# A change to a kernel

A Trainium2 kernel in raw Bass. Each change is traced through the code before it is run; then its result is given, and at the end why.

## The inputs

The reference program's inputs, by name, type and shape:

~~~text
L0_attn_x: float32 [8, 256, 128]
L0_attn_Wqkv: float32 [128, 384]
L0_attn_bqkv: float32 [384]
L0_attn_Wout: float32 [128, 128]
L0_attn_bout: float32 [128]
L0_attn_omega: float32 [2, 16, 8, 32]
L0_attn_quad_nodes: float32 [2]
L0_attn_quad_weights: float32 [2]
L0_ffn_wqkv: float32 [2, 128, 1536]
L0_ffn_q_scale: float32 [2, 64]
L0_ffn_k_scale: float32 [2, 64]
L0_ffn_wo: float32 [2, 512, 128]
L0_ffn_ln_g: float32 [2, 128]
L0_ffn_ln_b: float32 [2, 128]
L0_ffn_w1: float32 [2, 128, 682]
L0_ffn_b1: float32 [2, 682]
L0_ffn_w2: float32 [2, 341, 128]
L0_ffn_b2: float32 [2, 128]
~~~

## The kernel

This version passes the check below. Parts that the changes do not touch are left out, as marked.

~~~python
from contextlib import ExitStack
import concourse.bass as bass
import numpy as np
from concourse import mybir
P = 128
F32 = mybir.dt.float32
BF16 = mybir.dt.bfloat16
ALU = mybir.AluOpType
ACT = mybir.ActivationFunctionType
AXX = mybir.AxisListType.X
BATCH, SEQ, CH = 8, 256, 128
TILES = BATCH * SEQ // P
UPS = SEQ // P
DEPTH = 2
# ... lines 15 to 17 left out
QUAD = 32
GROUPS = A_HEADS // (P // QUAD)
HALF = P // 2
CLIP = 20.0
HEADS, DIM, WIN = 8, 64, 64
INNER = HEADS * DIM
HP = HEADS // 2
QK_SCALE = -8.0
KEYS = 2 * WIN
VCOL = DIM + 1
MASKED = 1e30
HID = CH * 4 * 2 // 3
HCH = -(-HID // P)
HLAST = HID - (HCH - 1) * P
EPS = 1e-5
def shape_constants():
    half = np.arange(0, DIM, 2, dtype=np.float32)
# ... lines 35 to 40 left out
    cos, sin = np.cos(freqs), np.sin(freqs)
    cos, sin = np.concatenate([cos, cos], 1), np.concatenate([-sin, sin], 1)
# ... lines 43 to 45 left out
    rot = rot.reshape(2, UPS, P, 2, DIM).transpose(0, 2, 1, 3, 4).astype(np.float32)
    q = np.arange(WIN)[:, None] + WIN
    k = np.arange(KEYS)[None, :]
    seen = (k <= q) & (q <= k + WIN)
# ... lines 50 to 56 stand in the diff
    node = ((s[:, None] // A_M) % A_R == np.arange(A_R)[None, :]).astype(np.float32)
    return {
        "c_rot_cos": np.ascontiguousarray(rot[0]), "c_rot_sin": np.ascontiguousarray(rot[1]),
        "c_masks": masks.astype(np.float32), "c_ident": np.eye(P, dtype=np.float32),
        "c_causal": causal, "c_owner": owner, "c_node": node,
    }
def build(nc, x, Wqkv, bqkv, Wout, bout, omega, nodes, weights, wqkv, q_scale, k_scale, wo, ln_g, ln_b,
          w1, b1, w2, b2, c_rot_cos, c_rot_sin, c_masks, c_ident, c_causal, c_owner, c_node, out):
    with ExitStack() as ctx:
        def sb(name, shape, dt=F32):
            return ctx.enter_context(nc.sbuf_tensor(name, shape, dt))
        def sem(name):
            return ctx.enter_context(nc.semaphore(name))
        x1 = sb("x1", [P, TILES, CH])
        xc = sb("xc", [P, TILES, CH])
        ident = sb("ident", [P, P])
        ident_bf = sb("ident_bf", [P, P], BF16)
        causal = sb("causal", [P, P])
        owner = sb("owner", [P, A_HEADS])
# ... lines 76 to 83 stand in the diff
        a_bout = sb("a_bout", [P, CH])
        omega_rows = sb("omega_rows", [P, A_R, A_M])
        omega_pad = sb("omega_pad", [P, A_HEADS, A_FEAT])
# ... lines 87 to 113 left out
        a_oT2 = sb("a_oT2", [P, SEQ])
        a_y = sb("a_y", [P, UPS, CH])
        b_wqkv = sb("b_wqkv", [P, 3 * INNER])
        b_wo = sb("b_wo", [P, HP, CH])
# ... lines 118 to 125 stand in the diff
        b_qk_rot = sb("b_qk_rot", [P, 2 * INNER])
# ... lines 127 to 133 stand in the diff
        b_p = sb("b_p", [P, HEADS, KEYS])
        b_pT = sb("b_pT", [P, HEADS, P])
        b_rs = sb("b_rs", [P, HEADS])
        b_o = sb("b_o", [P, HEADS, DIM])
        b_oT = sb("b_oT", [P, HP, P])
        c_w1 = sb("c_w1", [P, 2, HCH * P])
        c_w2 = sb("c_w2", [P, HCH, CH])
        c_b1 = sb("c_b1", [P, 2, HCH])
# ... lines 142 to 156 left out
        wide = [ctx.enter_context(nc.psum_tensor(f"wide{i}", [P, 1024], F32)) for i in range(3)]
        bank = [ctx.enter_context(nc.psum_tensor(f"bank{i}", [P, 512], F32)) for i in range(2)]
# ... lines 159 to 174 left out
        masks_ready = sem("masks_ready")
# ... lines 176 to 205 left out
        ay_ps = sem("ay_ps")
        ay_sb = sem("ay_sb")
        xc_ready = sem("xc_ready")
# ... lines 209 to 230 stand in the diff
        pT_sb = sem("pT_sb")
        o_ps = sem("o_ps")
        o_ready = sem("o_ready")
        oT_ps = sem("oT_ps")
        oT_sb = sem("oT_sb")
        wo_ps = sem("wo_ps")
        attn_added = sem("attn_added")
# ... lines 238 to 241 left out
        fT_sb = sem("fT_sb")
# ... lines 243 to 264 left out
        PARTS = 4
        STEPS_B = TILES
        STEPS_C = BATCH
        block = ctx.enter_context(nc.Block())
        def xt(buf, b, u=0, n=1):
            return buf[:, bass.ds(b * UPS + u, n), :]
        def flat(t):
            return t.rearrange("p a c -> p (a c)")
        def one(buf, b, u):
            return flat(xt(buf, b, u))
        @block.sync
        def _(sp):
# ... lines 277 to 293 left out
            for l in range(DEPTH):
# ... lines 295 to 305 left out
                for g in range(2):
                    sp.dma_start(c_w1[:, g, 0:HID], w1[l][:, g * HID:(g + 1) * HID]).then_inc(ffn_w_loaded, 16)
                    for c in range(HCH):
                        n = P if c < HCH - 1 else HLAST
                        at = g * HID + c * P
# ... lines 311 to 318 left out
            for f in range(PARTS):
                here = slice(f * TILES // PARTS, (f + 1) * TILES // PARTS)
# ... lines 321 to 324 left out
        def _(pool):
            G = nc.gpsimd
# ... lines 327 to 329 left out
            def inverse_root(out, x):
                shape = list(out.shape)
                G.tensor_tensor(x, x, power[:, 2:3].broadcast_to(shape), ALU.add)
                pool.drain()
                return G.tensor_tensor(out, x, power[:, 0:1].broadcast_to(shape), ALU.pow)
            def copied(out, x, b):
                if isinstance(b, int):
                    return G.tensor_tensor(out, x, power[:, 3:4].unsqueeze(2).broadcast_to(list(out.shape)), ALU.add)
                return G.tensor_copy(out, x)
            def inverse_norm(out, x):
                G.tensor_tensor(out, x, power[:, 0:1].broadcast_to(list(out.shape)), ALU.pow)
                pool.drain()
                return G.tensor_scalar(out, out, 1e12, None, ALU.min)
            def a_rstds(i, g):
                pool.wait_ge(a_var[i], g + 1)
                at = i * (1 + g % 2)
                inverse_root(rstd[:, at], st2[:, at, :, 1]).then_inc(a_rstd[i], 1)
# ... lines 347 to 355 left out
            x_rstds(0, slice(0, UPS))
            G.memset(a_vz[:], 0.0).then_inc(a_zeroed, 1)
            pool.wait_ge(a_zeroed, 1)
            G.memset(a_vz[:, :, :, :, A_DIM:A_DIM + 1].rearrange("p b u h c -> p (b u h) c"), 1.0).then_inc(a_zeroed, 1)
# ... lines 360 to 366 stand in the diff
            pool.wait_ge(const_loaded, CONST_LOADS * 16)
            for l in range(DEPTH):
                for u in range(UPS):
                    at = l * UPS + u
                    G.tensor_tensor(t_cos[:, at], rot_cos[:, u], qk_scale[:, l], ALU.mult).then_inc(tables_ready, 1)
                    for half in range(2):
                        here = slice(half * DIM // 2, (half + 1) * DIM // 2)
                        there = slice((1 - half) * DIM // 2, (2 - half) * DIM // 2)
                        G.tensor_tensor(t_sin[:, at, :, here], rot_sin[:, u, :, here],
                                        qk_scale[:, l, :, there], ALU.mult).then_inc(tables_ready, 1)
            for g in range(BATCH + 2):
                if g >= 2:
                    a_rstds(0, g - 2)
                if g + 2 < BATCH:
# ... lines 381 to 427 stand in the diff
                    G.tensor_tensor(xt(xc, b, 0, UPS), c_x[:], c_b2[:].unsqueeze(1).broadcast_to([P, UPS, CH]),
                                    ALU.add).then_inc(xb_ready, 1)
                def rstds(m):
# ... lines 431 to 437 left out
                pool.wait_ge(attn_added, l * STEPS_B + 3 * UPS)
# ... lines 439 to 446 left out
                with pool.Fori(0, BATCH - 3) as b:
                    pool.wait_ge(attn_added, l * STEPS_B + b * UPS + 4 * UPS)
# ... lines 449 to 451 left out
            for f in range(PARTS + 1):
                if f < PARTS:
                    here = slice(f * TILES // PARTS, (f + 1) * TILES // PARTS)
                    pool.wait_ge(f_var, f + 1)
                    inverse_root(f_rstd[:, here], f_st2[:, here, 1]).then_inc(f_rstd_ready, 1)
                if f >= 1:
                    here = slice((f - 1) * TILES // PARTS, f * TILES // PARTS)
# ... lines 459 to 461 left out
        def _(act):
            def copy(dst, src):
                return nc.scalar.activation(dst, src, ACT.Copy)
            def same(dst, src):
                return nc.scalar.activation(dst, src, ACT.Identity)
# ... lines 467 to 518 left out
            nc.scalar.activation(feat_ends[:], quad_t[:, 7], ACT.Exp).then_inc(feat_ends_exp, 1)
            a_qkT_out(0)
            act.wait_ge(prep_done, 1)
            a_features_exp(0)
# ... lines 523 to 599 stand in the diff
                        act.wait_ge(act_ready, m * HCH)
                    for c in range(HCH):
                        last = nc.scalar.activation(c_gelu[:, c], wide[1][:, c * SEQ:(c + 1) * SEQ], ACT.Gelu,
                                                    bias=c_b1[:, 1, c:c + 1])
# ... lines 604 to 626 left out
        def _(dve):
            V = nc.vector
            def mult(out, a, b):
                return V.tensor_tensor(out, a, b, ALU.mult)
# ... lines 631 to 709 left out
            def a_residual(g):
# ... lines 711 to 715 left out
                at = 1 + g % 2
# ... lines 717 to 752 left out
            for i in range(UPS, TILES):
                x_normalised(i).then_inc(xn_ready, 1)
# ... lines 755 to 761 stand in the diff
            then(mult(omega_pad[:],
                           omega_rows[:].rearrange("p r m -> p (r m)").unsqueeze(1).broadcast_to([P, A_HEADS, A_FEAT]),
                           owner[:].unsqueeze(2).broadcast_to([P, A_HEADS, A_FEAT])))
# ... lines 765 to 771 left out
            V.tensor_scalar(quad_t[:, 7, 1:2], feat_bias[:, 1:2], CLIP, None, ALU.add).then_inc(feat_bias_ready, 1)
# ... lines 773 to 776 left out
            V.tensor_copy(quad_t[:, 5], quad_t[:, 4]).then_inc(prep_done, 1)
            a_normalised(0)
            a_features_clip(0)
# ... lines 780 to 874 stand in the diff
                    stats(tiles, c_st6, c_st2, own=False).then_inc(c_var, 1)
                def c_normalised(m):
# ... lines 877 to 879 left out
                def c_gated(m):
                    dve.wait_ge(w1_ps, m + 1)
                    dve.wait_ge(gelu_sb, m + 1)
                    for c in range(HCH):
                        V.scalar_tensor_tensor(out=c_act[:, c], in0=wide[0][:, c * SEQ:(c + 1) * SEQ],
                                               scalar=c_b1[:, 0, c:c + 1], in1=c_gelu[:, c],
                                               op0=ALU.add, op1=ALU.mult).then_inc(act_ready, 1)
                def c_added(m, b):
                    dve.wait_ge(xb_ready, m + 1)
                    V.tensor_tensor(xt(xc, b, 0, UPS), xt(xc, b, 0, UPS),
                                    wide[2][:, 0:SEQ].rearrange("p (u c) -> p u c", u=UPS),
                                    ALU.add).then_inc(xc_ready, 1)
# ... lines 892 to 913 left out
            for f in range(PARTS + 1):
                if f < PARTS:
                    here = slice(f * TILES // PARTS, (f + 1) * TILES // PARTS)
# ... lines 917 to 924 left out
        def _(pe):
# ... lines 926 to 1016 left out
            def a_step(g):
                for j in range(4):
# ... lines 1019 to 1027 left out
                    if j == 0 and g + 2 < BATCH:
                        if g >= 2:
                            pe.wait_ge(ay_sb, g - 1)
# ... lines 1031 to 1035 left out
                    if j == 2 and 1 <= g <= BATCH:
                        if g + 1 < BATCH:
                            pe.wait_ge(aqkT_sb, g + 2)
                        if g >= 2:
                            pe.wait_ge(ay_sb, g - 1)
# ... lines 1041 to 1044 left out
            x_turned(range(UPS), bank[0], 0).then_inc(xnT_all_ps, 1)
            pe.wait_ge(xnT_all_sb, 1)
            a_qkv(0)
            x_turned(range(UPS, UPS + 8), wide[0], UPS).then_inc(xnT_all_ps, 1)
            x_turned(range(UPS + 8, TILES), wide[1], UPS + 8).then_inc(xnT_all_ps, 1)
# ... lines 1050 to 1054 left out
            pe.wait_ge(prep_done, 1)
            pe.wait_ge(xnT_all_sb, 3)
            a_features(0)
# ... lines 1058 to 1177 stand in the diff
                        last = T.transpose(wide[2][:, 512 + u * P:512 + (u + 1) * P], c_x[:, u], ident[:])
                    last.then_inc(fT_ps, 1)
# ... lines 1180 to 1187 stand in the diff
                    for u in range(UPS):
                        last = T.transpose(bank[0][:, u * P:(u + 1) * P], c_hn[:, u], ident[:])
                    last.then_inc(fhnT_ps, 1)
# ... lines 1191 to 1246 left out
        args.append(nc.dram_tensor(name, a.shape, mybir.dt.from_np(a.dtype), kind="ExternalInput").ap())
# ... lines 1248 to 1251 left out
~~~

## The check

Each version is built for the chip and then run in the instruction-level simulator with its race detector on. The run must end, and the outputs must be finite and agree with the reference within bounds. A version can fail by a data race, a semaphore race, a deadlock, NaN or inf, wrong values, a read of memory that it has not written, or a refusal by the build. The simulator fills memory that was never written with NaN and refuses most reads of bytes that still belong to an earlier tile.

## Change 1, to the kernel above

~~~diff
--- before.py
+++ after.py
@@ -50,7 +50,8 @@
     mask = np.where(seen, 0.0, MASKED)
     first = np.where(seen & (k >= WIN), 0.0, MASKED)
     swap = np.roll(np.arange(KEYS), WIN)
-    masks = np.stack([np.concatenate([first[:, swap], mask]), np.concatenate([mask[:, swap], mask])], 1)
+    masks = np.stack([np.stack([first[:, swap], mask], 1), np.stack([mask[:, swap], mask], 1)], 1)
+    masks = np.concatenate([masks, masks])
     s = np.arange(P)
     causal = (s[:, None] <= s[None, :]).astype(np.float32)
     owner = (s[:, None] // A_DIM == np.arange(A_HEADS)[None, :]).astype(np.float32)
@@ -76,8 +77,8 @@
         node_sel = sb("node_sel", [P, A_R])
         rot_cos = sb("rot_cos", [P, UPS, 2, DIM])
         rot_sin = sb("rot_sin", [P, UPS, 2, DIM])
-        masks_f = sb("masks_f", [P, 2, KEYS])
-        masks = sb("masks", [P, 2, 4, KEYS], BF16)
+        masks_f = sb("masks_f", [P, 2, 2, KEYS])
+        masks = sb("masks", [P, 2, 2, HP, KEYS], BF16)
         a_wqkv = sb("a_wqkv", [P, 3 * CH])
         a_bqkv = sb("a_bqkv", [P, 3 * CH])
         a_wout = sb("a_wout", [P, CH])
@@ -118,8 +119,7 @@
         qk_scale = sb("qk_scale", [P, DEPTH, 2, DIM])
         t_cos = sb("t_cos", [P, DEPTH * UPS, 2, DIM])
         t_sin = sb("t_sin", [P, DEPTH * UPS, 2, DIM])
-        hT = sb("hT", [P, WIN + SEQ + 1])
-        b_x = sb("b_x", [P, CH])
+        hT = sb("hT", [P, 2, SEQ + 1])
         b_sq = sb("b_sq", [P, 2 * INNER])
         b_ss = sb("b_ss", [P, 2 * HEADS])
         b_rn = sb("b_rn", [P, 2 * HEADS])
@@ -127,7 +127,7 @@
         b_ra = sb("b_ra", [P, 2 * INNER])
         b_rb = sb("b_rb", [P, 2 * INNER])
         b_qT = sb("b_qT", [P, HP, P])
-        b_kz = sb("b_kz", [P, HP, 2, 2, UPS, WIN])
+        b_kT = sb("b_kT", [P, HP, 2 * UPS, WIN])
         b_v = sb("b_v", [P, UPS, HEADS, VCOL])
         b_vb = sb("b_vb", [P, UPS, HEADS, VCOL])
         b_mx = sb("b_mx", [P, HEADS])
@@ -209,22 +209,25 @@
         tables_ready = sem("tables_ready")
         b_ss_ready = sem("b_ss_ready")
         b_rn_ready = sem("b_rn_ready")
-        rot_a = sem("rot_a")
+        q_rot = sem("q_rot")
+        k_rot = sem("k_rot")
         rot_sum = sem("rot_sum")
         mx_ready = sem("mx_ready")
         rs_ready = sem("rs_ready")
-        bx_ready = sem("bx_ready")
         hT_ps = sem("hT_ps")
         hT_sb = sem("hT_sb")
-        qk_ps = sem("qk_ps")
-        sq_sb = sem("sq_sb")
+        q_ps = sem("q_ps")
+        k_ps = sem("k_ps")
+        sqq_sb = sem("sqq_sb")
+        sqk_sb = sem("sqk_sb")
         v_ps = sem("v_ps")
         v_sb = sem("v_sb")
         vb_sb = sem("vb_sb")
         rot_ready = sem("rot_ready")
-        qkT_ps = sem("qkT_ps")
+        qT_ps = sem("qT_ps")
+        kT_ps = sem("kT_ps")
         qT_sb = sem("qT_sb")
-        kz_sb = sem("kz_sb")
+        kT_sb = sem("kT_sb")
         s_ps = sem("s_ps")
         p_exp = sem("p_exp")
         pT_ps = sem("pT_ps")
@@ -360,7 +363,7 @@
             x_rstds(1, slice(UPS, TILES))
             a_head_norms(0)
             a_head_norms(1)
-            for buf in (c_w1, c_w2, c_b1, hT, b_kz):
+            for buf in (c_w1, c_w2, c_b1, hT, b_kT):
                 G.memset(buf[:], 0.0).then_inc(zeroed, 1)
             for buf in (b_v, b_vb):
                 G.memset(buf[:], 1.0).then_inc(zeroed, 1)
@@ -381,47 +384,29 @@
                     a_head_norms(g + 2)
                 if g >= 2:
                     a_rstds(1, g - 2)
-            with pool.Fori(0, DEPTH) as l:
-                pool.wait_ge(xc_ready, l * STEPS_C + 1)
-                def taken(m, b, u):
-                    pool.wait_ge(hT_ps, m)
-                    copied(b_x[:].unsqueeze(1), xt(xc, b, u), b).then_inc(bx_ready, 1)
-                def head_norms(m):
+            for l in range(DEPTH):
+                def head_norms(i):
+                    m = l * STEPS_B + i
                     pool.wait_ge(b_ss_ready, m + 1)
+                    if m:
+                        pool.wait_ge(rot_ready, m)
                     inverse_norm(b_rn[:], b_ss[:]).then_inc(b_rn_ready, 1)
-                def values_beside(m, u):
                     pool.drain()
+                def values_beside(i):
+                    m, u = l * STEPS_B + i, i % UPS
                     pool.wait_ge(v_sb, m + 1)
-                    for n, (here, at) in enumerate(((slice(0, WIN), u), (slice(WIN, P), 1 - u))):
-                        if n:
-                            pool.drain()
+                    for here, at in ((slice(0, WIN), u), (slice(WIN, P), 1 - u)):
                         zero = power[here, 3:4].unsqueeze(2).broadcast_to([WIN, HEADS, DIM])
-                        last = G.tensor_tensor(b_vb[here, u, :, 0:DIM], b_v[here, at, :, 0:DIM], zero, ALU.add)
-                    last.then_inc(vb_sb, 1)
-                    pool.drain()
-                m0 = l * STEPS_B
-                copied(b_x[:].unsqueeze(1), xt(xc, 0, 0), 0).then_inc(bx_ready, 1)
-                taken(m0 + 1, 0, 1)
-                head_norms(m0)
-                values_beside(m0, 0)
-                pool.wait_ge(xc_ready, l * STEPS_C + 2)
-                taken(m0 + 2, 1, 0)
-                head_norms(m0 + 1)
-                with pool.Fori(0, BATCH - 2) as b:
-                    for u in range(UPS):
-                        m = m0 + b * UPS + u
-                        values_beside(m + 1, 1 - u)
-                        if u == 1:
-                            pool.wait_ge(xc_ready, l * STEPS_C + b + 3)
-                        taken(m + 3, b + 1 + u, 1 - u)
-                        head_norms(m + 2)
-                m2 = m0 + TILES - 4
-                values_beside(m2 + 1, 1)
-                taken(m2 + 3, BATCH - 1, 1)
-                head_norms(m2 + 2)
-                values_beside(m2 + 2, 0)
-                head_norms(m2 + 3)
-                values_beside(m2 + 3, 1)
+                        G.tensor_tensor(b_vb[here, u, :, 0:DIM], b_v[here, at, :, 0:DIM], zero, ALU.add
+                                        ).then_inc(vb_sb, 1)
+                        pool.drain()
+                def b_step(k):
+                    if k < TILES:
+                        head_norms(k)
+                    if 0 <= k - 1 < TILES:
+                        values_beside(k - 1)
+                for k in range(TILES + 4):
+                    b_step(k)
                 def stream_out(b):
                     copied(c_x[:], xt(xc, b, 0, UPS), b).then_inc(cx_ready, 1)
                     pool.drain()
@@ -523,77 +508,77 @@
             for g in range(BATCH + 1):
                 a_step(g)
             act.wait_ge(zeroed, B_SET)
-            with act.Fori(0, DEPTH) as l:
-                def b_shifted(m, u):
-                    act.wait_ge(hT_ps, m + 1)
-                    at = WIN + u * P
-                    copy(hT[0:64, at:at + P], bank[0][0:64, 0:P]).then_inc(hT_sb, 1)
-                    copy(hT[64:P, at + 1:at + 1 + P], bank[0][64:P, 0:P]).then_inc(hT_sb, 1)
-                def b_squares(m, parts=(0, 1)):
-                    for a in parts:
-                        here = slice(a * INNER, (a + 1) * INNER)
-                        act.wait_ge(qk_ps, m * 2 + 1 + a)
-                        nc.scalar.activation(b_sq[:, here], wide[1][:, here], ACT.Square).then_inc(sq_sb, 1)
-                def b_values(m, u):
+            for l in range(DEPTH):
+                def b_shifted(i):
+                    b, u = i // UPS % 2, i % UPS
+                    act.wait_ge(hT_ps, l * STEPS_B + i + 1)
+                    at = u * P
+                    copy(hT[0:64, b, at:at + P], wide[0][0:64, 0:P]).then_inc(hT_sb, 1)
+                    copy(hT[64:P, b, at + 1:at + 1 + P], wide[0][64:P, 0:P]).then_inc(hT_sb, 1)
+                def b_squares_q(i):
+                    m = l * STEPS_B + i
+                    act.wait_ge(q_ps, m + 1)
+                    if m:
+                        act.wait_ge(b_ss_ready, m)
+                    nc.scalar.activation(b_sq[:, 0:INNER], wide[1][:, 0:INNER], ACT.Square).then_inc(sqq_sb, 1)
+                def b_squares_k(i):
+                    act.wait_ge(k_ps, l * STEPS_B + i + 1)
+                    nc.scalar.activation(b_sq[:, INNER:2 * INNER], wide[1][:, INNER:2 * INNER],
+                                         ACT.Square).then_inc(sqk_sb, 1)
+                def b_values(i):
+                    m = l * STEPS_B + i
                     act.wait_ge(v_ps, m + 1)
-                    each = wide[2][:, 0:INNER].rearrange("p (h d) -> p h d", h=HEADS)
-                    copy(b_v[:, u, :, 0:DIM], each).then_inc(v_sb, 1)
-                def b_queries_keys(m, u):
-                    act.wait_ge(qkT_ps, m + 1)
-                    copy(b_qT[:], bank[0][:].rearrange("p (k t) -> p k t", t=P)).then_inc(qT_sb, 1)
-                    copy(b_kz[0:DIM, :, 0, :, u, :],
-                         bank[1][0:DIM].rearrange("p (k w t) -> p k w t", w=2, t=WIN)).then_inc(kz_sb, 1)
-                def b_exp(m, half):
+                    if m:
+                        act.wait_ge(vb_sb, 2 * m)
+                    each = bank[0][:].rearrange("p (h d) -> p h d", h=HEADS)
+                    copy(b_v[:, i % UPS, :, 0:DIM], each).then_inc(v_sb, 1)
+                def b_queries(i):
+                    act.wait_ge(qT_ps, l * STEPS_B + i + 1)
+                    copy(b_qT[:], wide[2][:, 512:1024].rearrange("p (k t) -> p k t", t=P)).then_inc(qT_sb, 1)
+                def b_keys(i):
+                    act.wait_ge(kT_ps, l * STEPS_B + i + 1)
+                    copy(b_kT[:, :, i % UPS::UPS, :],
+                         wide[2][:, 0:512].rearrange("p (k w t) -> p k w t", w=2, t=WIN)).then_inc(kT_sb, 1)
+                def b_exp(i, half):
                     if half == 0:
-                        act.wait_ge(mx_ready, m + 1)
-                    for h in range(half * HEADS // 2, (half + 1) * HEADS // 2):
-                        last = nc.scalar.activation(b_p[:, h], wide[0][:, h * KEYS:(h + 1) * KEYS], ACT.Exp,
+                        act.wait_ge(mx_ready, l * STEPS_B + i + 1)
+                    for h in range(half * HP, (half + 1) * HP):
+                        last = nc.scalar.activation(b_p[:, h], wide[2][:, h * KEYS:(h + 1) * KEYS], ACT.Exp,
                                                     bias=b_mx[:, h:h + 1], scale=-1.0)
                     last.then_inc(p_exp, 1)
-                def b_out_turned(m):
-                    act.wait_ge(oT_ps, m + 1)
+                def b_weights_turned(i, half):
+                    act.wait_ge(pT_ps, 2 * (l * STEPS_B + i) + half + 1)
+                    where = bank[1][:] if half else wide[0][:, 512:1024]
+                    copy(b_pT[:, half * HP:(half + 1) * HP], where.rearrange("p (h t) -> p h t", t=P)).then_inc(pT_sb, 1)
+                def b_out_turned(i):
+                    act.wait_ge(oT_ps, l * STEPS_B + i + 1)
                     copy(b_oT[:], bank[0][:].rearrange("p (k t) -> p k t", t=P)).then_inc(oT_sb, 1)
-                def b_step(m, u, back, ahead1, ahead2):
-                    if back:
-                        b_out_turned(m - 1)
-                    if ahead2:
-                        act.wait_ge(v_ps, m + 2)
-                        b_shifted(m + 2, u)
-                    b_exp(m, 0)
-                    b_exp(m, 1)
-                    if ahead1:
-                        act.wait_ge(vb_sb, m + 1)
-                        b_values(m + 1, 1 - u)
-                    if ahead2:
-                        b_squares(m + 2, (0,))
-                    for half in range(2):
-                        act.wait_ge(pT_ps, m * 2 + half + 1)
-                        heads = slice(half * HEADS // 2, (half + 1) * HEADS // 2)
-                        copy(b_pT[:, heads], wide[0][:, half * 512:half * 512 + 512].rearrange(
-                            "p (h t) -> p h t", t=P)).then_inc(pT_sb, 1)
-                    if ahead2:
-                        b_squares(m + 2, (1,))
-                    if ahead1:
-                        b_queries_keys(m + 1, 1 - u)
-                m0 = l * STEPS_B
-                b_shifted(m0, 0)
-                b_squares(m0)
-                b_values(m0, 0)
-                b_shifted(m0 + 1, 1)
-                b_squares(m0 + 1)
-                b_queries_keys(m0, 0)
-                b_step(m0, 0, False, True, True)
-                b_step(m0 + 1, 1, True, True, True)
-                with act.Fori(1, BATCH - 1) as b:
-                    for u in range(UPS):
-                        b_step(m0 + b * UPS + u, u, True, True, True)
-                b_step(m0 + TILES - 2, 0, True, True, False)
-                b_step(m0 + TILES - 1, 1, True, False, False)
-                b_out_turned(m0 + TILES - 1)
+                def b_step(k):
+                    if k < TILES:
+                        b_shifted(k)
+                    if 0 <= k - 3 < TILES:
+                        b_weights_turned(k - 3, 1)
+                    if 0 <= k - 4 < TILES:
+                        b_out_turned(k - 4)
+                    if k < TILES:
+                        b_squares_q(k)
+                    if 0 <= k - 2 < TILES:
+                        b_exp(k - 2, 0)
+                        b_exp(k - 2, 1)
+                    if k < TILES:
+                        b_squares_k(k)
+                    if 0 <= k - 1 < TILES:
+                        b_values(k - 1)
+                        b_keys(k - 1)
+                        b_queries(k - 1)
+                    if 0 <= k - 2 < TILES:
+                        b_weights_turned(k - 2, 0)
+                for k in range(TILES + 4):
+                    b_step(k)
                 def c_shifted(m):
                     act.wait_ge(fT_ps, m + 1)
-                    same(hT[0:64, WIN:WIN + SEQ], wide[2][0:64, 512:512 + SEQ]).then_inc(fT_sb, 1)
-                    same(hT[64:P, WIN + 1:WIN + 1 + SEQ], wide[2][64:P, 512:512 + SEQ]).then_inc(fT_sb, 1)
+                    same(hT[0:64, 0, 0:SEQ], wide[2][0:64, 512:512 + SEQ]).then_inc(fT_sb, 1)
+                    same(hT[64:P, 0, 1:1 + SEQ], wide[2][64:P, 512:512 + SEQ]).then_inc(fT_sb, 1)
                 def c_gelus(m, first):
                     act.wait_ge(w1_gate_ps, m + 1)
                     if not first:
@@ -755,7 +740,9 @@
             a_biased(1)
             a_squared_norms(1)
             dve.wait_ge(const_loaded, CONST_LOADS * 16)
-            V.tensor_copy(masks[:], masks_f[:].unsqueeze(2).broadcast_to([P, 2, 4, KEYS])).then_inc(masks_ready, 1)
+            V.tensor_copy(masks[:].rearrange("p a b k j -> p (a b) k j"),
+                          masks_f[:].rearrange("p a b j -> p (a b) j").unsqueeze(2).broadcast_to([P, 4, HP, KEYS])
+                          ).then_inc(masks_ready, 1)
             V.tensor_copy(ident_bf[:], ident[:]).then_inc(masks_ready, 1)
             dve.wait_ge(root_ready, 1)
             then(mult(omega_rows[:], omega_rows[:], quad_t[:, 4].unsqueeze(2).broadcast_to([P, A_R, A_M])))
@@ -780,95 +767,89 @@
             for g in range(BATCH + 3):
                 a_step(g)
             dve.wait_ge(tables_ready, TABLE_OPS)
-            with dve.Fori(0, DEPTH) as l:
-                each = "p (a h d) -> p a h d"
-                halves = "p (a h b d) -> p a h b d"
-                def table(t, u):
-                    return t[:, bass.ds(l * UPS + u, 1)].rearrange("p o a d -> p (o a) d")
-                def b_cosine(m, u, first=False, parts=(0, 1)):
-                    if not first and parts[0] == 0:
+            for l in range(DEPTH):
+                heads = "p (h d) -> p h d"
+                halves = "p (h b d) -> p h b d"
+                def b_cosine(i, a):
+                    m, at = l * STEPS_B + i, l * UPS + i % UPS
+                    if a == 0 and m:
                         dve.wait_ge(rot_ready, m)
-                    for a in parts:
-                        dve.wait_ge(sq_sb, m * 2 + 1 + a)
-                        here = slice(a * INNER, (a + 1) * INNER)
-                        mult(b_ra[:, here].rearrange("p (h d) -> p h d", d=DIM),
-                             wide[1][:, here].rearrange("p (h d) -> p h d", d=DIM),
-                             table(t_cos, u)[:, a].unsqueeze(1).broadcast_to([P, HEADS, DIM])).then_inc(rot_a, 1)
-                def b_sine(m, u):
-                    src = wide[1][:].rearrange(halves, a=2, h=HEADS, b=2)
-                    dst = b_rb[:].rearrange(halves, a=2, h=HEADS, b=2)
-                    for half in range(2):
-                        sin = table(t_sin, u)[:, :, half * DIM // 2:(half + 1) * DIM // 2]
-                        mult(dst[:, :, :, half, :], src[:, :, :, 1 - half, :],
-                             sin.unsqueeze(2).broadcast_to([P, 2, HEADS, DIM // 2])).then_inc(rot_a, 1)
-                def b_squared_norms(m):
-                    V.tensor_reduce(out=b_ss[:], in_=b_sq[:].rearrange("p (h d) -> p h d", d=DIM),
+                    here = slice(a * INNER, (a + 1) * INNER)
+                    mult(b_ra[:, here].rearrange(heads, d=DIM), wide[1][:, here].rearrange(heads, d=DIM),
+                         t_cos[:, at, a].unsqueeze(1).broadcast_to([P, HEADS, DIM])).then_inc(k_rot if a else q_rot, 1)
+                def b_sine(i, a):
+                    m, at = l * STEPS_B + i, l * UPS + i % UPS
+                    if a and m:
+                        dve.wait_ge(rot_sum, m)
+                    here = slice(a * INNER, (a + 1) * INNER)
+                    swapped = wide[1][:, here].rearrange(halves, h=HEADS, b=2)[:, :, ::-1, :]
+                    mult(b_rb[:, here].rearrange(halves, h=HEADS, b=2), swapped,
+                         t_sin[:, at, a].rearrange("p (b d) -> p b d", b=2).unsqueeze(1).broadcast_to(
+                             [P, HEADS, 2, DIM // 2])).then_inc(k_rot if a else q_rot, 1)
+                def b_squared_norms(i):
+                    m = l * STEPS_B + i
+                    dve.wait_ge(sqq_sb, m + 1)
+                    dve.wait_ge(sqk_sb, m + 1)
+                    V.tensor_reduce(out=b_ss[:], in_=b_sq[:].rearrange(heads, d=DIM),
                                     axis=AXX, op=ALU.add).then_inc(b_ss_ready, 1)
-                def b_rotated(m):
-                    dve.wait_ge(rot_a, m * 4 + 4)
+                def b_rotated(i):
+                    m = l * STEPS_B + i
+                    dve.wait_ge(q_rot, 2 * m + 2)
+                    dve.wait_ge(k_rot, 2 * m + 2)
                     V.tensor_tensor(b_ra[:], b_ra[:], b_rb[:], ALU.add).then_inc(rot_sum, 1)
-                def b_normalised(m):
+                def b_normalised(i):
+                    m = l * STEPS_B + i
                     dve.wait_ge(rot_sum, m + 1)
                     dve.wait_ge(b_rn_ready, m + 1)
-                    mult(b_qk_rot[:].rearrange("p (h d) -> p h d", d=DIM), b_ra[:].rearrange("p (h d) -> p h d", d=DIM),
+                    if m:
+                        dve.wait_ge(qT_ps, m)
+                    mult(b_qk_rot[:].rearrange(heads, d=DIM), b_ra[:].rearrange(heads, d=DIM),
                          b_rn[:].unsqueeze(2).broadcast_to([P, 2 * HEADS, DIM])).then_inc(rot_ready, 1)
-                def b_odd_keys(m, u):
-                    dve.wait_ge(qkT_ps, m + 1)
-                    V.tensor_copy(b_kz[DIM:P, :, 1, :, u, :], bank[1][DIM:P].rearrange(
-                        "p (k w t) -> p k w t", w=2, t=WIN)).then_inc(kz_sb, 1)
-                def b_maximum(m):
+                def b_maximum(i):
+                    m = l * STEPS_B + i
                     dve.wait_ge(s_ps, m + 1)
-                    V.tensor_reduce(out=b_mx[:], in_=wide[0][:].rearrange("p (h j) -> p h j", j=KEYS),
+                    if m:
+                        dve.wait_ge(p_exp, 2 * m)
+                    V.tensor_reduce(out=b_mx[:], in_=wide[2][:].rearrange("p (h j) -> p h j", j=KEYS),
                                     axis=AXX, op=ALU.min).then_inc(mx_ready, 1)
-                def b_weighted(m):
-                    dve.wait_ge(o_ps, m + 1)
-                    o_v = wide[2][:].rearrange("p (g c) -> p g c", c=512)[:, :, 0:4 * VCOL]
-                    o_v = o_v.rearrange("p g (h d) -> p g h d", d=VCOL)
-                    rs = b_rs[:].rearrange("p (g h) -> p g h", g=2).unsqueeze(3)
+                o_v = wide[0][:].rearrange("p (g c) -> p g c", c=512)[:, :, 0:4 * VCOL].rearrange(
+                    "p g (h d) -> p g h d", d=VCOL)
+                rs = b_rs[:].rearrange("p (g h) -> p g h", g=2).unsqueeze(3)
+                def b_sums_inverted(i):
+                    dve.wait_ge(o_ps, l * STEPS_B + i + 1)
                     V.reciprocal(rs, o_v[:, :, :, DIM:VCOL]).then_inc(rs_ready, 1)
+                def b_weighted(i):
+                    m = l * STEPS_B + i
                     dve.wait_ge(rs_ready, m + 1)
+                    if m:
+                        dve.wait_ge(oT_ps, m)
                     mult(b_o[:].rearrange("p (g h) d -> p g h d", g=2), o_v[:, :, :, 0:DIM],
                          rs.broadcast_to([P, 2, HEADS // 2, DIM])).then_inc(o_ready, 1)
-                def b_added(m, b, u):
-                    dve.wait_ge(wo_ps, m + 1)
-                    V.tensor_tensor(one(xc, b, u), one(xc, b, u), bank[1][:, 0:CH],
-                                    ALU.add).then_inc(attn_added, 1)
-                def b_step(m, b, u, back, ahead1, ahead2):
-                    b_maximum(m)
-                    if ahead1:
-                        b_rotated(m + 1)
-                    if back:
-                        b_added(m - 1, b, u - 1)
-                    if ahead1:
-                        b_normalised(m + 1)
-                    if ahead2:
-                        b_cosine(m + 2, u, parts=(0,))
-                    if ahead1:
-                        b_odd_keys(m + 1, 1 - u)
-                    if ahead2:
-                        b_cosine(m + 2, u, parts=(1,))
-                        b_squared_norms(m + 2)
-                    b_weighted(m)
-                    if ahead2:
-                        b_sine(m + 2, u)
-                m0 = l * STEPS_B
-                b_cosine(m0, 0, first=True)
-                b_squared_norms(m0)
-                b_sine(m0, 0)
-                b_rotated(m0)
-                b_normalised(m0)
-                b_odd_keys(m0, 0)
-                b_cosine(m0 + 1, 1)
-                b_squared_norms(m0 + 1)
-                b_sine(m0 + 1, 1)
-                b_step(m0, 0, 0, False, True, True)
-                b_step(m0 + 1, 0, 1, True, True, True)
-                with dve.Fori(1, BATCH - 1) as b:
-                    for u in range(UPS):
-                        b_step(m0 + b * UPS + u, b, u, True, True, True)
-                b_step(m0 + TILES - 2, BATCH - 1, 0, True, True, False)
-                b_step(m0 + TILES - 1, BATCH - 1, 1, True, False, False)
-                b_added(m0 + TILES - 1, BATCH - 1, 1)
+                def b_added(i):
+                    dve.wait_ge(wo_ps, l * STEPS_B + i + 1)
+                    V.tensor_tensor(xc[:, i], xc[:, i], bank[1][:, 0:CH], ALU.add).then_inc(attn_added, 1)
+                def b_step(k):
+                    if 0 <= k - 1 < TILES:
+                        b_cosine(k - 1, 0)
+                        b_cosine(k - 1, 1)
+                    if 0 <= k - 2 < TILES:
+                        b_maximum(k - 2)
+                    if 0 <= k - 1 < TILES:
+                        b_rotated(k - 1)
+                    if 0 <= k - 3 < TILES:
+                        b_sums_inverted(k - 3)
+                    if 0 <= k - 1 < TILES:
+                        b_normalised(k - 1)
+                    if 0 <= k - 3 < TILES:
+                        b_weighted(k - 3)
+                    if 0 <= k - 4 < TILES:
+                        b_added(k - 4)
+                    if k < TILES:
+                        b_squared_norms(k)
+                        b_sine(k, 1)
+                        b_sine(k, 0)
+                for k in range(TILES + 4):
+                    b_step(k)
                 tiles = [bank[1][:, u * CH:(u + 1) * CH] for u in range(UPS)]
                 def c_stats(m):
                     dve.wait_ge(fh_ps, m + 1)
@@ -1058,120 +1039,133 @@
             for g in range(BATCH + 2):
                 a_step(g)
             pe.wait_ge(masks_ready, 2)
-            with pe.Fori(0, DEPTH) as l:
-                def b_stream(m):
-                    pe.wait_ge(bx_ready, m + 1)
-                    T.transpose(bank[0][:, 0:P], b_x[:], ident[:]).then_inc(hT_ps, 1)
-                def b_qk(m, u, first=False):
-                    pe.wait_ge(hT_sb, m * 2 + 2)
-                    if not first:
-                        pe.wait_ge(rot_a, m * 4)
-                    at = WIN + u * P
-                    for a in range(2):
-                        T.matmul(wide[1][:, a * INNER:(a + 1) * INNER], hT[:, at:at + P],
-                                 b_wqkv[:, a * INNER:(a + 1) * INNER], start=True, stop=True).then_inc(qk_ps, 1)
-                def b_values(u):
-                    at = WIN + u * P
-                    T.matmul(wide[2][:, 0:INNER], hT[:, at:at + P], b_wqkv[:, 2 * INNER:3 * INNER],
-                             start=True, stop=True).then_inc(v_ps, 1)
-                def b_turn(m):
+            for l in range(DEPTH):
+                def b_input_turned(i):
+                    m = l * STEPS_B + i
+                    pe.wait_ge(xc_ready, l * STEPS_C + i // UPS + 1)
+                    if i >= 4:
+                        pe.wait_ge(o_ready, m - 3)
+                    T.transpose(wide[0][:, 0:P], xc[:, i], ident[:]).then_inc(hT_ps, 1)
+                def b_project(i, a, out):
+                    at = i % UPS * P
+                    return T.matmul(out, hT[:, i // UPS % 2, at:at + P], b_wqkv[:, a * INNER:(a + 1) * INNER],
+                                    start=True, stop=True)
+                def b_queries(i):
+                    m = l * STEPS_B + i
+                    pe.wait_ge(hT_sb, 2 * m + 2)
+                    if i:
+                        pe.wait_ge(q_rot, 2 * m)
+                    b_project(i, 0, wide[1][:, 0:INNER]).then_inc(q_ps, 1)
+                def b_keys(i):
+                    if i:
+                        pe.wait_ge(k_rot, 2 * (l * STEPS_B + i))
+                    b_project(i, 1, wide[1][:, INNER:2 * INNER]).then_inc(k_ps, 1)
+                def b_values(i):
+                    if 0 < i < 3:
+                        pe.wait_ge(v_sb, l * STEPS_B + i)
+                    b_project(i, 2, bank[0][:]).then_inc(v_ps, 1)
+                def b_turn(i, a, out):
+                    for c in range(HP):
+                        at = a * INNER + c * P
+                        last = T.transpose(out[:, c * P:(c + 1) * P], b_qk_rot[:, at:at + P], ident[:])
+                    return last
+                def b_turned(i):
+                    m = l * STEPS_B + i
                     pe.wait_ge(rot_ready, m + 1)
-                    for c in range(2 * HP):
-                        last = T.transpose(bank[c // HP][:, c % HP * P:(c % HP + 1) * P],
-                                           b_qk_rot[:, c * P:(c + 1) * P], ident[:])
-                    last.then_inc(qkT_ps, 1)
-                def b_masks(u, half):
+                    if i:
+                        pe.wait_ge(p_exp, 2 * m)
+                    elif l:
+                        pe.wait_ge(xc_ready, (l + 1) * STEPS_C)
+                    b_turn(i, 1, wide[2][:, 0:512]).then_inc(kT_ps, 1)
+                    b_turn(i, 0, wide[2][:, 512:1024]).then_inc(qT_ps, 1)
+                def b_masks(u):
                     kind = 0 if u == 0 else 1
-                    T.matmul(wide[0][:, half * 512:half * 512 + 512], ident_bf[:],
-                             masks[:, kind].rearrange("p h j -> p (h j)"), start=True, stop=False)
-                def b_scores(u):
+                    for w in range(2):
+                        for r in range(2):
+                            rows = slice(r * DIM, (r + 1) * DIM)
+                            T.matmul(wide[2][w * WIN:(w + 1) * WIN, r * 512:(r + 1) * 512], ident_bf[rows, rows],
+                                     masks[rows, kind, w].rearrange("p k j -> p (k j)"), start=True, stop=False)
+                def b_scores(i):
+                    m, u = l * STEPS_B + i, i % UPS
+                    pe.wait_ge(qT_sb, m + 1)
+                    pe.wait_ge(kT_sb, m + 1)
+                    b_masks(u)
                     for k in range(HP):
-                        out_k = wide[0][:, k * 2 * KEYS:(k + 1) * 2 * KEYS]
-                        out_k = out_k.rearrange("p (h c t) -> p h c t", h=2, t=WIN)
-                        for c in range(2):
-                            for w in range(2):
-                                keys = b_kz[:, k, :, c, 1 - u if c > w else u, :]
-                                last = T.matmul(out_k[w * WIN:(w + 1) * WIN, :, c, :],
-                                                b_qT[:, k, w * WIN:(w + 1) * WIN], keys,
-                                                start=False, stop=k % 2 == 1 and c == 1)
+                        for w in range(2):
+                            slots = slice(u, u + 2 * UPS - 1, UPS) if w else slice(u, 4 - u, 3 - 2 * u)
+                            for r in range(2):
+                                rows = slice(r * DIM, (r + 1) * DIM)
+                                at = r * 512 + k * KEYS
+                                last = T.matmul(wide[2][w * WIN:(w + 1) * WIN, at:at + KEYS],
+                                                b_qT[rows, k, w * WIN:(w + 1) * WIN], b_kT[rows, k, slots, :],
+                                                start=False, stop=k == HP - 1)
                     last.then_inc(s_ps, 1)
-                def b_queries_keys_out(m):
-                    pe.wait_ge(qT_sb, m + 1)
-                    pe.wait_ge(kz_sb, m * 2 + 2)
-                def b_out_turn(m):
+                def b_weights_turned(i, half):
+                    m = l * STEPS_B + i
+                    pe.wait_ge(p_exp, 2 * m + half + 1)
+                    if half == 0 and i:
+                        pe.wait_ge(o_ready, m)
+                    if half and i >= 2:
+                        pe.wait_ge(attn_added, m - 1)
+                    elif half and l == 0 and i == 0:
+                        pe.wait_ge(ay_sb, BATCH)
+                    where = bank[1][:] if half else wide[0][:, 512:1024]
+                    for n in range(HP):
+                        last = T.transpose(where[:, n * P:(n + 1) * P], b_p[:, half * HP + n], ident[:])
+                    last.then_inc(pT_ps, 1)
+                def b_weighted(i, r):
+                    m, u = l * STEPS_B + i, i % UPS
+                    if r == 0:
+                        pe.wait_ge(vb_sb, 2 * m + 2)
+                    pe.wait_ge(pT_sb, 2 * m + r + 1)
+                    for k in range(HP):
+                        h = 2 * k + r
+                        at = h // 4 * 512 + h % 4 * VCOL
+                        for w in range(2):
+                            last = T.matmul(wide[0][w * WIN:(w + 1) * WIN, at:at + VCOL],
+                                            b_pT[:, r * HP + k, w * WIN:(w + 1) * WIN],
+                                            (b_vb, b_v)[w][:, u, h, :], start=True, stop=True)
+                    if r:
+                        last.then_inc(o_ps, 1)
+                def b_out_turn(i):
+                    m = l * STEPS_B + i
                     pe.wait_ge(o_ready, m + 1)
+                    pe.wait_ge(v_sb, l * STEPS_B + min(i + 3, TILES))
                     for k in range(HP):
                         last = T.transpose(bank[0][:, k * P:(k + 1) * P],
                                            b_o[:, 2 * k:2 * k + 2].rearrange("p h d -> p (h d)"), ident[:])
                     last.then_inc(oT_ps, 1)
-                def b_out(m):
+                def b_out(i):
+                    pe.wait_ge(oT_sb, l * STEPS_B + i + 1)
                     for k in range(HP):
                         last = T.matmul(bank[1][:, 0:CH], b_oT[:, k], b_wo[:, k], start=k == 0, stop=k == HP - 1)
                     last.then_inc(wo_ps, 1)
-                def b_step(m, u, back, ahead1, ahead2):
-                    if back:
-                        b_out_turn(m - 1)
-                    if ahead1:
-                        b_values(1 - u)
-                    if back:
-                        pe.wait_ge(oT_sb, m)
-                    if ahead2:
-                        b_stream(m + 2)
-                    if back:
-                        b_out(m - 1)
-                    if ahead2:
-                        b_qk(m + 2, u)
-                    for half in range(2):
-                        pe.wait_ge(p_exp, m * 2 + 1 + half)
-                        for h in range(half * HEADS // 2, (half + 1) * HEADS // 2):
-                            last = T.transpose(wide[0][:, h * P:(h + 1) * P], b_p[:, h], ident[:])
-                        last.then_inc(pT_ps, 1)
-                    if ahead1:
-                        if back:
-                            pe.wait_ge(attn_added, m)
-                        b_turn(m + 1)
-                        pe.wait_ge(pT_sb, m * 2 + 1)
-                        b_masks(1 - u, 0)
-                    pe.wait_ge(pT_sb, m * 2 + 2)
-                    if ahead1:
-                        pe.wait_ge(v_sb, m + 2)
-                    pe.wait_ge(vb_sb, m + 1)
-                    for h in range(HEADS):
-                        for w in range(2):
-                            at = h // 4 * 512 + h % 4 * VCOL
-                            last = T.matmul(wide[2][w * WIN:(w + 1) * WIN, at:at + VCOL],
-                                            b_pT[:, h, w * WIN:(w + 1) * WIN], (b_vb, b_v)[w][:, u, h, :],
-                                            start=True, stop=True)
-                    last.then_inc(o_ps, 1)
-                    if ahead1:
-                        b_masks(1 - u, 1)
-                        b_queries_keys_out(m + 1)
-                        b_scores(1 - u)
-                m0 = l * STEPS_B
+                def b_step(k):
+                    if k < TILES:
+                        b_input_turned(k)
+                    if 0 <= k - 2 < TILES:
+                        b_scores(k - 2)
+                    if k < TILES:
+                        b_queries(k)
+                    if 0 <= k - 3 < TILES:
+                        b_weighted(k - 3, 0)
+                        b_weighted(k - 3, 1)
+                    if 0 <= k - 4 < TILES:
+                        b_out(k - 4)
+                    if k < TILES:
+                        b_keys(k)
+                    if 0 <= k - 1 < TILES:
+                        b_values(k - 1)
+                        b_turned(k - 1)
+                    if 0 <= k - 2 < TILES:
+                        b_weights_turned(k - 2, 0)
+                    if 0 <= k - 3 < TILES:
+                        b_out_turn(k - 3)
+                    if 0 <= k - 2 < TILES:
+                        b_weights_turned(k - 2, 1)
                 pe.wait_ge(attn_w_loaded, (l + 1) * (ATTN_LOADS * 16))
-                b_stream(m0)
-                b_qk(m0, 0, first=True)
-                pe.wait_ge(xc_ready, (l + 1) * STEPS_C)
-                b_values(0)
-                b_stream(m0 + 1)
-                b_qk(m0 + 1, 1)
-                pe.wait_ge(hT_sb, m0 * 2 + 4)
-                b_turn(m0)
-                for half in range(2):
-                    b_masks(0, half)
-                b_queries_keys_out(m0)
-                b_scores(0)
-                pe.wait_ge(v_sb, m0 + 1)
-                b_step(m0, 0, False, True, True)
-                b_step(m0 + 1, 1, True, True, True)
-                with pe.Fori(1, BATCH - 1) as b:
-                    for u in range(UPS):
-                        b_step(m0 + b * UPS + u, u, True, True, True)
-                b_step(m0 + TILES - 2, 0, True, True, False)
-                b_step(m0 + TILES - 1, 1, True, False, False)
-                b_out_turn(m0 + TILES - 1)
-                pe.wait_ge(oT_sb, m0 + TILES)
-                b_out(m0 + TILES - 1)
+                for k in range(TILES + 4):
+                    b_step(k)
                 def c_stream(m):
                     pe.wait_ge(cx_ready, m + 1)
                     for u in range(UPS):
@@ -1180,8 +1174,8 @@
                 def c_back(m):
                     pe.wait_ge(fT_sb, m * 2 + 2)
                     for u in range(UPS):
-                        at = WIN + u * P
-                        last = T.transpose(bank[1][:, u * P:(u + 1) * P], hT[:, at:at + P], ident[:])
+                        at = u * P
+                        last = T.transpose(bank[1][:, u * P:(u + 1) * P], hT[:, 0, at:at + P], ident[:])
                     last.then_inc(fh_ps, 1)
                 def c_normed(m):
                     pe.wait_ge(fhn_ready, (m + 1) * UPS)
~~~

### Trace

1. Hunks in diff order.
- Constants: `masks` becomes [128, kind, w, KEYS]; `masks_f` and `masks` tiles follow that shape.
- Buffers: `hT` becomes [P, 2, 257], `b_x` goes, `b_kz` becomes `b_kT` [P, HP, 4, WIN].
- Semaphores: `rot_a`, `qk_ps`, `sq_sb`, `qkT_ps` split into q and k; `bx_ready` goes; `kz_sb` becomes `kT_sb`.
- Pool: unrolled loop with `head_norms(k)` and `values_beside(k-1)`; `vb_sb` rises 2 per tile.
- ACT: unrolled 20-step pipeline; PSUM sources move among `wide[0..2]` and `bank[0..1]`; C writes `hT[:, 0]`.
- DVE: mask copy reshaped; new pipeline with cosine, maximum, rotated, sums, normalised, weighted, added, norms, sine.
- PE: transposes read `xc` directly; scores use 64-row tiles; new waits; `c_back` reads `hT[:, 0]`.

2. Masks and scores. The stack gives [64, 2, 2, 128], concatenated to 128 rows, so `masks[rows, kind, w]` holds the 64 query rows in each half. `b_kT[:, :, i % UPS::UPS, :]` puts tile parity u, window w in slot u+2w. For w=1 the slots are u and u+2: previous window, then current, which fits the unswapped mask. For w=0, u=0 gives slots 0 and 3, and u=1 gives 1 and 2: current, then previous, which fits `swap`. `b_vb` rows 0:64 come from parity u and 64:128 from 1-u, the same order. Head 2k+r sits in slot r*HP+k in `b_p` and `b_pT`, and `b_weighted` reads `b_pT[:, r * HP + k]` with `h = 2 * k + r`. Values agree.

3. Could the two row tiles collide? r=0 writes columns 0:512 and r=1 writes 512:1024 of `wide[2]`, two banks. Per the Trainium skill's PSUM page, different row tiles may not share a bank at one time, but column tiles may. The mask matmul with `start=True` spans its whole bank on its partitions before any score adds. Closed.

4. `hT`: tile i writes columns u*128 on rows 0:64 and u*128+1 on rows 64:128, ending at column 256 of 257. Column 0 of the lower rows stays zero from `G.memset`. `b_values(k-1)` reads at most columns 0:128 of its batch half while `b_shifted(k)` with u=1 writes 128 or 129 upward. A new batch uses the other half, whose reader `b_values(k-3)` precedes `hT_ps` of tile k on PE. Closed.

5. `wide[1]`. `b_queries(i)` waits `q_rot` 2m, both the sine and cosine of every earlier tile. ACT squares finish before `b_squared_norms` passes `sqq_sb` and `sqk_sb`, and DVE reads the banks after that. For m=5: `q_rot` 10 means tiles 0..4 are read. `b_sq` is held by `b_ss_ready` m, `b_ra` by `rot_ready` m, `b_rb` by `rot_sum` m, `b_rn` by `rot_ready` m, and `b_ss` by the `b_rn_ready` wait in `b_normalised(k-1)` ahead of the norms.

6. `wide[2]`. `b_turned(i)` waits `p_exp` 2m, so both exp halves of tile i-1 are done; scores wait `qT_sb` and `kT_sb`. At l=1, i=0 it waits `xc_ready` 16. At l=0, i=0 the waits `rot_ready` 1 and `hT_sb` 2 lie past phase A on DVE and ACT. Closed.

7. `wide[0]`. Input transpose k waits `o_ready` m-3, tile k-4, the last tile whose output was issued. `b_queries(k)` passes `hT_sb` before `b_weighted(k-3)` rewrites the bank. `b_weights_turned(i,0)` waits `o_ready` m, and `b_weighted` waits `pT_sb` 2m+1. The first transpose at l=0 waits only `xc_ready` 1; the last phase A readers of `wide[0]` are in left-out lines, so nothing is concluded.

8. `bank[0]`. Values of tile k-1 follow `b_out(k-4)`, which waited `oT_sb` for the transposed output. `b_out_turn(k-3)` waits `v_sb` k. Tiles 1 and 2 have their own `v_sb` wait, and tile 3 follows `b_out_turn(0)` with `v_sb` 3. Closed.

9. `b_v` and `b_vb`: ACT waits `vb_sb` 2m, so Pool has read the older half; `v_ps` of tile i follows `b_weighted(i-2)` on PE, so both slots are free. Closed.

10. Deadlock, at middle step k=8. PE needs `o_ready` 5 (DVE step 7), `hT_sb` 18 (ACT step 8, first entry), `q_rot` 16 (DVE step 8 start), and `pT_sb` 12 (ACT step 8, second entry, fed by PE step 7). `b_turned(7)` needs `rot_ready` 8, after maximum(6) and sums(5), both fed by earlier PE entries, and `p_exp` 14. `b_out_turn(5)` needs `v_sb` 8, behind `k_ps` 9, already issued. No cycle.

11. `bank[1]`, middle trips. It holds the half-1 transposed weights and the output projection. `b_out(k-4)` follows `b_weighted(k-3, 1)`, which waited `pT_sb` 2m+2, so the weights are copied. Is the preceding projection, tile k-5, already read by `b_added(k-5)`? `b_weights_turned(k-3, 1)` at PE step k-1 has `if half and i >= 2: pe.wait_ge(attn_added, m - 1)`. At k=8, i=5 waits `attn_added` 4, covering tile 3 = k-5. Closed there.

12. The same bank at the last trips, l=0. PE step 17 runs `b_weights_turned(15, 1)` and waits `attn_added` 14, so tiles 0..13 are read. Step 18 runs `b_weighted(15)`, `b_out(14)` into `bank[1][:, 0:CH]` with `wo_ps` 15, then `b_out_turn(15)` waiting `o_ready` 16 and `v_sb` 16. Step 19 runs only `b_out(15)`, which writes `bank[1][:, 0:CH]` after `pe.wait_ge(oT_sb, ... + 16)`. No weights transpose remains at steps 18 and 19, so the `attn_added` wait is gone with it.

13. Does `oT_sb` 16 imply `b_added(14)`? It comes from ACT `b_out_turned(15)`, fed by `oT_ps` 16, fed by `o_ready` 16. DVE step 18 order is `b_sums_inverted(15)`, `b_weighted(15)`, then `b_added(14)`. `o_ready` 16 is raised before `b_added(14)`. ACT and Pool supply no other edge to PE here. The old DVE order put `b_added(m - 1)` before `b_weighted(m)`, so there `o_ready` covered the read; the new order does not. Hence the PE write of tile 15 and the DVE read of tile 14 touch the same bytes unordered, in both layers. The Trainium skill's PSUM page calls a TensorE write against a VectorE read in one bank and quadrant a collision, and says the engines need a semaphore.

14. Weighing: masks, head order, key slots and the steady pipeline hold, and the waits have no cycle. The missing edge at the drain of the pipeline is present whatever the timing, although real overlap needs a slow DVE. With a race detector on, the forecast is a data race on `bank[1]` between `b_out(15)` and `b_added(14)`.

Verdict before the run: it fails with a data race (chance of passing: 5 in 100).

### Result

The version failed with a data race.

~~~text
PsumBankConflict: PSUM bank conflict (core 0): PE WRITE(bank1) and the earlier DVE READ(bank1) both use PSUM bank 7, partitions 0-31, and nothing orders them: the earlier instruction is DVE instruction #513 and engine PE is only synchronized with DVE instructions through #512.
Prior Instruction I-3058 : DVE TensorTensor wait:S[wo_ps]>=15 out=[dt.float32@xc_set+1792:[[2048, 128], [1, 128]]] in=[dt.float32@xc_set+1792:[[2048, 128], [1, 128]], dt.float32@bank1_set:[[512, 128], [1, 128]]] op=AluOpType.add  update:S[attn_added]++1
Current Instruction I-6234 :  PE Matmult wait:S[oT_sb]>=16 out=[dt.float32@bank1_set:[[512, 128], [1, 128]]] in=[dt.float32@b_wo_set:[[512, 128], [1, 128]], dt.float32@b_oT_set:[[512, 128], [1, 128]]] start_tensor_calc=True stop_tensor_calc=False tile_size=(128, 128) tile_position=(0, 0) 
~~~

## Trying a fix

Steps 12 and 13 found this fault. `wo_ps` >= 15 marks `b_added(14)`, DVE #513; `oT_sb` >= 16 marks `b_out(15)`. DVE #512 is then `b_weighted(15)`, which raises `o_ready`. `b_out` itself needs the missing `attn_added` wait, whatever other work its step holds.

~~~diff
--- before.py
+++ after.py
@@ -1137,4 +1137,6 @@
                     last.then_inc(oT_ps, 1)
                 def b_out(i):
+                    if i:
+                        pe.wait_ge(attn_added, l * STEPS_B + i)
                     pe.wait_ge(oT_sb, l * STEPS_B + i + 1)
                     for k in range(HP):
~~~

Before `b_out(15)` writes, the count `l * STEPS_B + 15` covers `b_added(14)`, in both layers. `b_added(i - 1)` stands one DVE step earlier and needs only projections and outputs that PE has already issued, so no cycle forms. The main risk is a later fault that this stop hid: `c_back` reuses `bank[1]` after `b_added(15)`, with its ordering likely in left-out lines, and layer 1 has not been reached. Chance of passing: 83 in 100.

The patched version passed the check.

The patched version passes: the ordering fault is gone, and none hidden behind it showed, layer 1 included; it was not run on a chip. The patch cures the fault. For tiles 1 to 14 the wait repeats what `b_weights_turned(i + 1, 1)` already asks, so only the illegal overlap goes. The forecast's "needs only projections and outputs" is false: DVE entries ahead of `b_added` also need `s_ps`, `qT_ps` and Pool's `b_rn_ready`. That the ordering of `c_back` lay in left-out lines was a guess.

## Why change 1 failed

The deciding rule is in the message and in the Trainium skill's PSUM page, which asks for a semaphore per bank and quadrant. Before the change, `b_step` called `b_added(m - 1, b, u - 1)` ahead of `b_weighted(m)`, so `o_ready` covered the read at every tile, the last included. By that page a chip would be harmed if the accesses overlap, with an error, wrong read data, or both; the failing version was not run on one.

The trace in hindsight. The forecast was right, and steps 12 and 13 decided it. Step 7 left the first use of `wide[0]` open because the phase A readers are in left-out lines, and concluded nothing; the patched version's pass favours it in the checker. That pass also supports the steps on masks, key slots and absence of deadlock, again in the checker only. "in both layers" follows from the code, as the message shows only layer 0.

To carry over. When a software pipeline reorders an engine's reads after a signal another engine relies on, check the drain steps: a wait carried by a stage that ends earlier may no longer guard the last writes to a buffer that the engines share.
